# A change to a kernel

A Trainium2 kernel in raw Bass. Each change is traced through the code before it is run; then its result is given, and at the end why.

## The inputs

From the reference program:

~~~python
kernel_name = 'mk_rec_standalone_d1_rec_r8_645f4d'
~~~

The reference program's inputs, by name, type and shape:

~~~text
r_dense_x: float32 [512, 13]
r_sparse_x: int32 [512, 26]
L0_rec_emb: float32 [26, 6250, 128]
L0_rec_bw0: float32 [13, 512]
L0_rec_bb0: float32 [512]
L0_rec_bw1: float32 [512, 256]
L0_rec_bb1: float32 [256]
L0_rec_bw2: float32 [256, 128]
L0_rec_bb2: float32 [128]
L0_rec_tw0: float32 [479, 1024]
L0_rec_tb0: float32 [1024]
L0_rec_tw1: float32 [1024, 1024]
L0_rec_tb1: float32 [1024]
L0_rec_tw2: float32 [1024, 512]
L0_rec_tb2: float32 [512]
L0_rec_tw3: float32 [512, 256]
L0_rec_tb3: float32 [256]
L0_rec_tw4: float32 [256, 1]
L0_rec_tb4: float32 [1]
~~~

## The kernel

This version passes the check below.

~~~python
from contextlib import ExitStack
import numpy as np
import concourse.bass as bass
from concourse import mybir
from concourse.alu_op_type import AluOpType as ALU
F32 = mybir.dt.float32
F32R = mybir.dt.float32r
I32 = mybir.dt.int32
U32 = mybir.dt.uint32
ACT = mybir.ActivationFunctionType
P = 128
BATCH, DENSE = 512, 13
CHUNKS = BATCH // P
TABLES, VOCAB, DIM = 26, 6250, 128
FEATS = TABLES + 1
QUAD = 32
HALVES = 2
HALF = P // HALVES
PER_GATHER = P // HALF
GATHERS = TABLES // PER_GATHER
LOT = 4
LOTS = -(-GATHERS // LOT)
QUADS = P // QUAD
PAIR_COLS = QUAD + FEATS
GROUPS = HALF // QUADS
BANKS = 4
BANK_GROUPS = GROUPS // BANKS
SET = 11
LAST = FEATS - 2 * SET
HOPS = (SET - 1) // 2
SET_COLS = SET - 1
PAIR_TILES = 3
PAIR_ROWS = [SET * SET, 2 * SET * LAST + (LAST - 1) * (LAST - 1), 2 * SET * HOPS]
TILE_ROWS = [PAIR_ROWS[0], PAIR_ROWS[1], PAIR_ROWS[2] + 1]
PINS = [16, 32, 32]
B0, B1, B2 = 512, 256, 128
T0, T1, T2, T3 = 1024, 1024, 512, 256
NB = 512
TOP_ROWS = T1 + T2 + 2 * T3
LO_COLS = 256
SMALL = 8
def pair_order():
    def within(base, flat):
        return base + flat // SET_COLS, base + flat % SET_COLS
    across = [(SET + n, m) for n in range(SET) for m in range(SET)]
    last = [(n, 2 * SET + m) for n in range(2 * SET) for m in range(LAST)]
    last += [(2 * SET + n, 2 * SET + 1 + m) for n in range(LAST - 1) for m in range(LAST - 1)]
    inside = [within(base, n * SET + 1 + h) for base in (0, SET) for n in range(SET_COLS) for h in range(HOPS)]
    inside += [within(base, SET_COLS * SET_COLS + HOPS + h) for base in (0, SET) for h in range(HOPS)]
    return [across, last, inside]
def pair_weights(w, bias):
    out = np.zeros((PAIR_TILES, P, w.shape[1]), w.dtype)
    placed = set()
    for i, rows in enumerate(pair_order()):
        for row, (n, m) in enumerate(rows):
            a, b = max(n, m), min(n, m)
            if a != b and (a, b) not in placed:
                placed.add((a, b))
                out[i, row] = w[DIM + a * (a - 1) // 2 + b]
    assert len(placed) == FEATS * (FEATS - 1) // 2
    out[PAIR_TILES - 1, PAIR_ROWS[PAIR_TILES - 1]] = bias
    return out
def by_partition(w):
    k, n = w.shape
    return np.ascontiguousarray(w.reshape(k // P, P, n).transpose(1, 0, 2).reshape(P, k // P * n))
def flat(ap, offset, dims):
    return bass.AP(tensor=ap.tensor, offset=offset, ap=dims)
def after(eng, sem, count):
    if count > 0:
        eng.wait_ge(sem, count)
def rec_kernel(nc, x_turned, sparse, emb, bw, small, w0_bot, w0_pairs, w1, w2, w3_in, top_rows, scratch, out):
    with ExitStack() as ctx:
        def sb(name, shape, dt=F32, scope=ctx):
            return scope.enter_context(nc.sbuf_tensor(name, shape, dt))
        def sem(name):
            return ctx.enter_context(nc.semaphore(name))
        w0h = sb("w0h", [P, PAIR_TILES, T0], F32R)
        w1h = sb("w1h", [P, T0 // P, T1], F32R)
        w2h = sb("w2h", [P, T1 // P, T2], F32R)
        with ExitStack() as early:
            w0r = sb("w0r", [P, PAIR_TILES, T0], F32, early)
            w1r = sb("w1r", [P, T0 // P, T1], F32, early)
            w2r = sb("w2r", [P, T1 // P, T2], F32, early)
        w0l = sb("w0l", [P, PAIR_TILES, T0], F32R)
        w1l = sb("w1l", [P, T0 // P, T1], F32R)
        w2l = sb("w2l", [P, T1 // P, T2], F32R)
        bot_part = sb("bot_part", [P, CHUNKS - 1, T0])
        small_in = sb("small_in", [P, SMALL])
        c0, c1, c2, bias4 = small_in[:, 0:4], small_in[:, 4:6], small_in[:, 6:7], small_in[0:1, 7:8]
        ident = sb("ident", [P, P])
        botT = sb("botT", [P, BATCH])
        rows = sb("rows", [P, HALVES * GATHERS, DIM])
        featT = sb("featT", [P, HALVES, HALF, QUAD])
        pairs = sb("pairs", [P, PAIR_TILES, P])
        index = sb("index", [P, CHUNKS, HALVES * GATHERS], U32)
        with ExitStack() as early:
            x0T = sb("x0T", [DENSE, BATCH], F32, early)
            h1T = sb("h1T", [P, B1 // P, BATCH], F32, early)
            v0 = sb("v0", [DENSE, B0], F32, early)
        w3h = sb("w3h", [P, T2 // P, T3], F32R)
        with ExitStack() as early:
            w3r = sb("w3r", [P, T2 // P, T3], F32, early)
        w3l = sb("w3l", [P, T2 // P, T3], F32R)
        with ExitStack() as early:
            index_raw = sb("index_raw", [P, CHUNKS, HALVES * GATHERS], I32, early)
            index_tmp = sb("index_tmp", [P, CHUNKS, HALVES * GATHERS], F32, early)
            index_base = sb("index_base", [P, CHUNKS, HALVES * GATHERS], I32, early)
            v1 = sb("v1", [P, B0 // P, B1], F32, early)
            v2 = sb("v2", [P, B1 // P, B2], F32, early)
            h0T = sb("h0T", [P, B0 // P, BATCH], F32, early)
        dots = sb("dots", [P, FEATS, HALF])
        y2h = sb("y2h", [P, T2 // P, P], F32R)
        y2l = sb("y2l", [P, T2 // P, P], F32R)
        top = sb("top", [P, TOP_ROWS])
        bias1, bias2 = top[:, 0:T1], top[:, T1:T1 + T2]
        bias3, w4 = top[:, T1 + T2:T1 + T2 + T3], top[:, T1 + T2 + T3:TOP_ROWS]
        with ExitStack() as early:
            botTh = sb("botTh", [P, BATCH], F32R, early)
            botTl = sb("botTl", [P, BATCH], F32R, early)
        y_evac = sb("y_evac", [P, 2, NB])
        with ExitStack() as early:
            wbh = sb("wbh", [P, T0], F32R, early)
            wbr = sb("wbr", [P, T0], F32, early)
        with ExitStack() as early:
            sb("wbh_again", [P, T0], F32R, early)
            wbl = sb("wbl", [P, T0], F32R, early)
        y_split = sb("y_split", [P, 2, 2, NB], F32R)
        yh, yl = y_split[:, :, 0, :], y_split[:, :, 1, :]
        xh = sb("xh", [P, PAIR_TILES, P], F32R)
        xl = sb("xl", [P, PAIR_TILES, P], F32R)
        ident_r = xl[:, 0, :]
        y3 = y_evac[:, 1, 0:T3]
        y4c = sb("y4c", [P, 1])
        y4 = sb("y4", [1, P])
        def banks(name, n=1):
            return ctx.enter_context(nc.psum_tensor(name, [P, n * NB], F32))[:]
        acc = [banks("acc0"), banks("acc1")]
        turned = [banks("turned0"), banks("turned1")]
        feat = banks("feat", BANKS)
        def feat_bank(j):
            return feat[:, j * NB:(j + 1) * NB]
        def acc_of(c, half):
            return acc[half]
        bottom_banks = acc + [feat_bank(2), feat_bank(3)]
        s_sparse, s_dense, s_small, s_w3, s_top, s_one = map(
            sem, ("sparse_in", "dense_in", "small_in", "w3_in", "top_rows_in", "ones_set"))
        s_v = [sem(f"bottom_weights{i}_in") for i in range(3)]
        s_base, s_ident0, s_ident, s_chain, s_index, s_pad = map(
            sem, ("index_base_set", "ident_zero", "ident_set", "index_chain", "index_ready", "pad_set"))
        s_wh, s_wb, s_wl, s_identr = map(sem, ("weight_hi", "weight_hi_in_psum", "weight_lo_halves", "ident_rounded"))
        s_l0b, s_h0, s_l1b, s_h1, s_l2b, s_bot = map(
            sem, ("bot0_done", "h0_ready", "bot1_done", "h1_ready", "bot2_done", "botT_ready"))
        s_gather = [sem(f"gathered{j}") for j in range(HALVES * LOTS)]
        s_ft, s_fa, s_fd, s_fb = map(sem, ("lot_turned", "lot_copied_act", "lot_copied_dve", "bot_feature_copied"))
        s_z, s_za, s_zd = map(sem, ("dots_done", "dots_copied_act", "dots_copied_dve"))
        s_scr = [sem(f"scratch{h}_written") for h in range(HALVES)]
        s_pin = [[sem(f"half{h}_pairs{i}_in") for i in range(PAIR_TILES)] for h in range(HALVES)]
        s_bh, s_bl, s_pre, s_prea, s_pred = map(
            sem, ("bot_hi", "bot_lo", "bot_part_done", "bot_part_copied_act", "bot_part_copied_dve"))
        s_xhp, s_xlp = map(sem, ("pairs_hi", "pairs_lo"))
        s_l = [sem(f"layer{i}_done") for i in range(4)]
        s_e = [sem(f"layer{i}_copied") for i in range(3)]
        s_t = [sem(f"layer{i}_turned") for i in range(3)]
        s_yh = [sem(f"layer{i}_hi") for i in range(2)]
        s_yl = [sem(f"layer{i}_lo") for i in range(2)]
        s_w3h, s_w3l, s_y2h, s_y2l, s_y3, s_y4c, s_l4, s_y4, s_out = map(
            sem, ("w3_hi", "w3_lo", "y2_hi", "y2_lo", "layer3_copied", "layer4_sum", "layer4_turned", "out_ready",
                  "out_written"))
        def two(w, k):
            return w[:, k:k + 2, :].rearrange("p k n -> p (k n)")
        pieces, sources = [(wbr[:], wbh[:], wbl[:])], [w0_bot]
        for i in range(PAIR_TILES):
            pieces.append((w0r[:, i, :], w0h[:, i, :], w0l[:, i, :]))
            sources.append(w0_pairs[i])
        for k in range(T0 // P):
            pieces.append((w1r[:, k, :], w1h[:, k, :], w1l[:, k, :]))
            sources.append(w1[k * P:(k + 1) * P, :])
        UPPER = len(pieces)
        NEAR = UPPER - 2
        for k in range(0, T1 // P, 2):
            pieces.append((two(w2r, k), two(w2h, k), two(w2l, k)))
            sources.append(w2[:, k * T2:(k + 2) * T2])
        total = len(pieces)
        s_piece = [sem(f"weights{n}_in") for n in range(total)]
        PARTS = 2 * (CHUNKS - 1)
        part_banks = [turned[g % 2] for g in range(PARTS)]
        def bot_part_out(eng, copy, g, done):
            eng.wait_ge(s_pre, g + 1)
            copy(bot_part[:, g // 2, g % 2 * NB:(g % 2 + 1) * NB], part_banks[g]).then_inc(done, 1)
        def layer3_block(c):
            return (feat_bank(0) if c == CHUNKS - 1 else turned[0])[:, 0:T3]
        def y2_half(y2, half):
            return y2[:, 2 * half:2 * half + 2, :].rearrange("p k b -> p (k b)")
        def lot_size(j):
            return min(LOT, GATHERS - LOT * j)
        def lot_out(h, j):
            n = PER_GATHER * lot_size(j)
            at = 1 + PER_GATHER * LOT * j
            return (featT[:, h, :, at:at + n].rearrange("d b n -> d n b"),
                    feat_bank(j)[:, 0:n * HALF].rearrange("d (n b) -> d n b", b=HALF))
        GROUP_COLS = NB // BANK_GROUPS
        def dot_quadrant(h, q):
            at = q * GROUPS
            block_ = feat[QUAD * q:QUAD * q + FEATS, :].rearrange("n (g c) -> n c g", c=GROUP_COLS)
            return dots[HALF * h:HALF * h + FEATS, :, at:at + GROUPS], block_[:, q * FEATS:(q + 1) * FEATS, :]
        def dots_free(eng, c, h):
            after(eng, s_pin[h][0], PINS[0] * c)
            after(eng, s_pin[h][1], PINS[1] * c)
            after(eng, s_scr[h], 32 * c)
        def products(h, n0, ns, m0, ms):
            return dots[HALF * h + n0:HALF * h + n0 + ns, m0:m0 + ms, :]
        def pair_rows(h, i, row, n):
            return pairs[row:row + n, i, h * HALF:(h + 1) * HALF]
        def across_out(eng, c, h):
            eng.wait_ge(s_za, HALVES * c + h + 1)
            eng.wait_ge(s_zd, HALVES * c + h + 1)
            after(eng, s_xlp, PAIR_TILES * c)
            eng.dma_start(pair_rows(h, 0, 0, PAIR_ROWS[0]), products(h, SET, SET, 0, SET)).then_inc(s_pin[h][0], 16)
        FIRST_PACED = 36
        block = ctx.enter_context(nc.Block())
        @block.sync
        def _(sp):
            sp.dma_start(index_raw[:], sparse).then_inc(s_sparse, 16)
            sp.dma_start(x0T[:], x_turned).then_inc(s_dense, 16)
            sp.dma_start(v0[:], bw[0]).then_inc(s_v[0], 16)
            def load_piece(n):
                sp.dma_start(pieces[n][0], sources[n]).then_inc(s_piece[n], 16)
            sp.dma_start(v1[:], bw[1]).then_inc(s_v[1], 16)
            sp.dma_start(v2[:], bw[2]).then_inc(s_v[2], 16)
            for n in range(UPPER):
                load_piece(n)
            def pairs_back(c, h):
                sp.wait_ge(s_za, HALVES * c + h + 1)
                sp.wait_ge(s_zd, HALVES * c + h + 1)
                after(sp, s_pin[h][2], PINS[2] * c)
                for t in range(2):
                    sp.dma_start(scratch[h, t], products(h, t * SET, SET, t * SET, SET_COLS)).then_inc(s_scr[h], 16)
                after(sp, s_xlp, PAIR_TILES * c)
                if (c, h) == (0, 0):
                    sp.wait_ge(s_one, 1)
                both = 2 * SET * LAST
                sp.dma_start(pair_rows(h, 1, 0, both), products(h, 0, 2 * SET, 2 * SET, LAST)).then_inc(s_pin[h][1], 16)
                sp.dma_start(pair_rows(h, 1, both, PAIR_ROWS[1] - both),
                             products(h, 2 * SET, LAST - 1, 2 * SET + 1, LAST - 1)).then_inc(s_pin[h][1], 16)
                sp.wait_ge(s_scr[h], 32 * (c + 1))
                base = h * 2 * SET * SET_COLS
                main = 2 * SET_COLS * HOPS
                sp.dma_start(pair_rows(h, 2, 0, main),
                             flat(scratch, (base + 1) * HALF,
                                  [[SET * HALF, 2 * SET_COLS], [HALF, HOPS], [1, HALF]])).then_inc(s_pin[h][2], 16)
                sp.dma_start(pair_rows(h, 2, main, 2 * HOPS),
                             flat(scratch, (base + SET_COLS * SET_COLS + HOPS) * HALF,
                                  [[SET * SET_COLS * HALF, 2], [HALF, HOPS], [1, HALF]])).then_inc(s_pin[h][2], 16)
            def write_out(c):
                sp.wait_ge(s_y4, c + 1)
                sp.dma_start(flat(out, c * P, [[P, 1], [1, P]]), y4[:]).then_inc(s_out, 16)
            for c in range(CHUNKS):
                for h in range(HALVES):
                    pairs_back(c, h)
                if c == 0:
                    for n in range(UPPER, total):
                        load_piece(n)
                    sp.wait_ge(s_bot, 1)
                    sp.dma_start(w3r[:].rearrange("p k n -> p (k n)"), w3_in).then_inc(s_w3, 16)
                    sp.dma_start(top[:], flat(top_rows, 0, [[0, P], [1, TOP_ROWS]])).then_inc(s_top, 16)
                else:
                    write_out(c - 1)
            write_out(CHUNKS - 1)
            sp.wait_ge(s_out, 16 * CHUNKS)
        @block.gpsimd
        def _(pool):
            for t in range(PER_GATHER):
                pool.iota(index_base[t * HALF:(t + 1) * HALF], pattern=[[0, CHUNKS * HALVES], [PER_GATHER * VOCAB, GATHERS]],
                          base=t * VOCAB, channel_multiplier=0).then_inc(s_base, 1)
            pool.wait_ge(s_base, PER_GATHER)
            pool.memset(ident[:], 0.0).then_inc(s_ident0, 1)
            pool.wait_ge(s_ident0, 1)
            pool.affine_select(out=ident[:], in_=ident[:], compare_op=ALU.not_equal, fill=1.0, base=0,
                               pattern=[[-1, P]], channel_multiplier=1).then_inc(s_ident, 1)
            table = emb.rearrange("t v d -> (t v) d")
            def fill_pace(g):
                if g == 14:
                    pool.wait_ge(s_wb, 6)
                if g == 16:
                    pool.wait_ge(s_h1, B1 // P)
                if g == 18:
                    pool.wait_ge(s_ft, LOTS)
                if g == 20:
                    pool.wait_ge(s_z, 1)
                if g == 24:
                    pool.wait_ge(s_ft, LOTS + 1)
                if g == 26:
                    pool.wait_ge(s_ft, LOTS + 2)
                if g == 29:
                    pool.wait_ge(s_ft, 2 * LOTS)
                if g == 31:
                    pool.wait_ge(s_z, 2)
            def chunk_pace(c, i):
                lots = HALVES * LOTS * (c + 1)
                if c == 0 and i == 1:
                    pool.wait_ge(s_ft, lots + 1)
                if c > 0 and i == 0:
                    pool.wait_ge(s_l[2], 2 * c - 1)
                if c > 0 and i == 1:
                    pool.wait_ge(s_l[2], 2 * c)
                if i == 3:
                    pool.wait_ge(s_l[0], 2 * c + 1)
                if c > 0 and i == 5:
                    pool.wait_ge(s_l[3], c)
                if i == 6:
                    pool.wait_ge(s_t[0], 2 * c + 1)
                if i == 8:
                    pool.wait_ge(s_t[0], 2 * c + 2)
                if i == 10:
                    pool.wait_ge(s_ft, lots + 2)
                if i == 12:
                    pool.wait_ge(s_ft, lots + LOTS)
                if i == 15:
                    pool.wait_ge(s_z, 2 * c + 3)
                if i == 17:
                    pool.wait_ge(s_l[1], 2 * c + 1)
                if i == 18:
                    pool.wait_ge(s_ft, lots + LOTS + 2)
                if i == 19:
                    pool.wait_ge(s_ft, lots + 2 * LOTS)
                if i == 21:
                    pool.wait_ge(s_l[1], 2 * c + 2)
                if i == 22:
                    pool.wait_ge(s_z, 2 * c + 4)
                if i == 24:
                    pool.wait_ge(s_t[1], 2 * c + 2)
            def pace(g):
                if g < FIRST_PACED:
                    fill_pace(g)
                else:
                    chunk_pace((g - FIRST_PACED) // (HALVES * GATHERS), (g - FIRST_PACED) % (HALVES * GATHERS))
            def gather_lot(c, h, j):
                after(pool, s_ft, HALVES * LOTS * (c - 1) + LOTS * h + j + 1)
                for g in range(LOT * j, LOT * j + lot_size(j)):
                    i = h * GATHERS + g
                    pace(c * HALVES * GATHERS + i)
                    pool.indirect_dma_start(
                        rows[:, i, :], None, table,
                        bass.IndirectOffsetOnAxis(ap=index[:, c, i:i + 1], axis=0)).then_inc(s_gather[LOTS * h + j], 16)
            for c in range(CHUNKS):
                for h in range(HALVES):
                    pool.wait_ge(s_index, min(HALVES * c + h, 2) + 1)
                    for j in range(LOTS):
                        gather_lot(c, h, j)
        @block.scalar
        def _(act):
            act.dma_start(small_in[:], small).then_inc(s_small, 16)
            def weight_hi(n):
                raw, hi, _ = pieces[n]
                act.wait_ge(s_piece[n], 16)
                nc.scalar.copy(hi, raw).then_inc(s_wh, 1)
            def feature_lot(c, h, j):
                act.wait_ge(s_ft, LOTS * (HALVES * c + h) + j + 1)
                nc.scalar.copy(*lot_out(h, j)).then_inc(s_fa, 1)
            def dots_out(c, h):
                dots_free(act, c, h)
                act.wait_ge(s_z, HALVES * c + h + 1)
                nc.scalar.copy(*dot_quadrant(h, 0))
                nc.scalar.copy(*dot_quadrant(h, 1)).then_inc(s_za, 1)
                across_out(act, c, h)
            def split_hi(layer, c, half):
                act.wait_ge(s_t[layer], 2 * c + half + 1)
                nc.scalar.activation(yh[:, half, :], turned[half][:], ACT.Relu).then_inc(s_yh[layer], 1)
            def pairs_hi(c, i):
                for h in range(HALVES):
                    act.wait_ge(s_pin[h][i], PINS[i] * (c + 1))
                after(act, s_l[0], 2 * c)
                nc.scalar.copy(xh[0:TILE_ROWS[i], i, :], pairs[0:TILE_ROWS[i], i, :]).then_inc(s_xhp, 1)
            def layer2_out(c, half):
                act.wait_ge(s_t[2], 2 * c + half + 1)
                nc.scalar.activation(y2_half(y2h, half), turned[half][:, 0:T2 // 2], ACT.Relu).then_inc(s_y2h, 1)
            def layer4_out(c):
                act.wait_ge(s_l4, c + 1)
                after(act, s_out, 16 * c)
                nc.scalar.activation(y4[:], turned[1][0:1, 0:P], ACT.Relu,
                                     bias=bias4).then_inc(s_y4, 1)
            def bottom0(o):
                act.wait_ge(s_l0b, o + 1)
                nc.scalar.activation(h0T[:, o, :], bottom_banks[o][:], ACT.Relu,
                                     bias=c0[:, o:o + 1]).then_inc(s_h0, 1)
            def bottom1(o):
                act.wait_ge(s_l1b, o + 1)
                nc.scalar.activation(h1T[:, o, :], turned[o][:], ACT.Relu, bias=c1[:, o:o + 1]).then_inc(s_h1, 1)
            def bottom2():
                act.wait_ge(s_l2b, 1)
                nc.scalar.activation(botT[:], turned[0][:], ACT.Relu, bias=c2).then_inc(s_bot, 1)
            def bottom2_hi():
                act.wait_ge(s_bot, 1)
                nc.scalar.copy(botTh[:], botT[:]).then_inc(s_bh, 1)
            act.wait_ge(s_small, 16)
            for o in range(B0 // P):
                bottom0(o)
            act.wait_ge(s_ident, 1)
            nc.scalar.copy(ident_r, ident[:]).then_inc(s_identr, 1)
            for n in range(0, 5):
                weight_hi(n)
            act.wait_ge(s_pad, 1)
            feature_lot(0, 0, 0)
            for n in range(5, 7):
                weight_hi(n)
            for o in range(B1 // P):
                bottom1(o)
            bottom2()
            feature_lot(0, 0, 2)
            bottom2_hi()
            weight_hi(7)
            dots_out(0, 0)
            weight_hi(8)
            feature_lot(0, 1, 0)
            bot_part_out(act, nc.scalar.copy, 0, s_prea)
            weight_hi(9)
            bot_part_out(act, nc.scalar.copy, 2, s_prea)
            weight_hi(NEAR)
            bot_part_out(act, nc.scalar.copy, PARTS - 2, s_prea)
            feature_lot(0, 1, 2)
            bot_part_out(act, nc.scalar.copy, PARTS - 1, s_prea)
            dots_out(0, 1)
            weight_hi(NEAR + 1)
            def chunk(c):
                end = c == CHUNKS - 1
                pairs_hi(c, 0)
                if c > 0:
                    layer2_out(c - 1, 1)
                pairs_hi(c, 1)
                pairs_hi(c, 2)
                if c == 0:
                    feature_lot(1, 0, 0)
                split_hi(0, c, 0)
                if c > 0:
                    layer4_out(c - 1)
                split_hi(0, c, 1)
                if c > 0 and not end:
                    feature_lot(c + 1, 0, 0)
                if c == 0:
                    weight_hi(UPPER)
                    act.wait_ge(s_w3, 16)
                    nc.scalar.copy(w3h[:], w3r[:]).then_inc(s_w3h, 1)
                if not end:
                    feature_lot(c + 1, 0, 2)
                    if c == 0:
                        weight_hi(UPPER + 1)
                    dots_out(c + 1, 0)
                    if c == 0:
                        weight_hi(UPPER + 2)
                    feature_lot(c + 1, 1, 0)
                    if c == 0:
                        weight_hi(UPPER + 3)
                    feature_lot(c + 1, 1, 2)
                split_hi(1, c, 0)
                if not end:
                    dots_out(c + 1, 1)
                split_hi(1, c, 1)
                layer2_out(c, 0)
            for c in range(CHUNKS):
                chunk(c)
            layer2_out(CHUNKS - 1, 1)
            layer4_out(CHUNKS - 1)
        @block.vector
        def _(dve):
            nc.vector.memset(pairs[96:P, :, :], 1.0).then_inc(s_one, 1)
            dve.wait_ge(s_sparse, 16)
            def indices(n, part):
                raw, tmp = part(index_raw), part(index_tmp)
                nc.vector.tensor_scalar(tmp, raw, 0.0, float(VOCAB), ALU.is_lt, ALU.mult).then_inc(s_chain, 1)
                dve.wait_ge(s_chain, 3 * n + 1)
                nc.vector.tensor_tensor(tmp, tmp, raw, ALU.add).then_inc(s_chain, 1)
                dve.wait_ge(s_chain, 3 * n + 2)
                nc.vector.tensor_scalar(tmp, tmp, 0.0, float(VOCAB - 1), ALU.max, ALU.min).then_inc(s_chain, 1)
                dve.wait_ge(s_base, PER_GATHER)
                dve.wait_ge(s_chain, 3 * n + 3)
                nc.vector.tensor_tensor(part(index), tmp, part(index_base), ALU.add).then_inc(s_index, 1)
            indices(0, lambda t: t[:, 0, 0:GATHERS])
            indices(1, lambda t: t[:, 0, GATHERS:])
            indices(2, lambda t: t[:, 1:, :])
            nc.vector.memset(featT[:, :, :, FEATS:QUAD], 0.0).then_inc(s_pad, 1)
            def weight_lo(n):
                raw_, hi, lo = pieces[n]
                for x in range(2):
                    if n < NEAR:
                        cols = slice(x * NB, (x + 1) * NB)
                        dve.wait_ge(s_wb, 2 * n + x + 1)
                        ins = nc.vector.tensor_tensor(lo[:, cols], raw_[:, cols], acc[x], ALU.subtract)
                    else:
                        dve.wait_ge(s_wh, n + 1)
                        for at in range(x * NB, (x + 1) * NB, LO_COLS):
                            cols = slice(at, at + LO_COLS)
                            ins = nc.vector.tensor_tensor(lo[:, cols], raw_[:, cols], hi[:, cols].bitcast(F32),
                                                          ALU.subtract)
                    ins.then_inc(s_wl, 1)
            def feature_lot(c, h, j):
                dve.wait_ge(s_ft, LOTS * (HALVES * c + h) + j + 1)
                nc.vector.tensor_copy(*lot_out(h, j)).then_inc(s_fd, 1)
            def bot_feature(c, h):
                dve.wait_ge(s_bot, 1)
                at = c * P + h * HALF
                nc.vector.tensor_copy(featT[:, h, :, 0].rearrange("d (g s) -> d s g", s=QUADS),
                                      botT[:, at:at + HALF].rearrange("d (s g) -> d s g", s=QUADS)).then_inc(s_fb, 1)
            def dots_out(c, h):
                dots_free(dve, c, h)
                dve.wait_ge(s_z, HALVES * c + h + 1)
                nc.vector.tensor_copy(*dot_quadrant(h, 2))
                nc.vector.tensor_copy(*dot_quadrant(h, 3)).then_inc(s_zd, 1)
            def pairs_lo(c, i):
                dve.wait_ge(s_xhp, PAIR_TILES * c + i + 1)
                n = TILE_ROWS[i]
                nc.vector.tensor_tensor(xl[0:n, i, :], pairs[0:n, i, :], xh[0:n, i, :].bitcast(F32),
                                        ALU.subtract).then_inc(s_xlp, 1)
            def copy_out(layer, c, half):
                if layer == 2:
                    dve.wait_ge(s_l[2], 2 * c + half + 1)
                    cols = slice(half * T2 // 2, (half + 1) * T2 // 2)
                    nc.vector.tensor_tensor(y_evac[:, 0, cols], acc_of(c, half)[:, cols], bias2[:, cols],
                                            ALU.add).then_inc(s_e[2], 1)
                    return
                dve.wait_ge(s_l[layer], 2 * c + half + 1)
                if layer == 0 and c > 0:
                    ins = nc.vector.tensor_tensor(y_evac[:, half, :], acc_of(c, half)[:],
                                                  bot_part[:, c - 1, half * NB:(half + 1) * NB], ALU.add)
                elif layer == 0:
                    ins = nc.vector.tensor_copy(y_evac[:, half, :], acc_of(c, half)[:])
                else:
                    ins = nc.vector.tensor_tensor(y_evac[:, half, :], acc_of(c, half)[:],
                                                  bias1[:, half * NB:(half + 1) * NB], ALU.add)
                ins.then_inc(s_e[layer], 1)
            def split_lo(layer, c, half):
                dve.wait_ge(s_yh[layer], 2 * c + half + 1)
                nc.vector.scalar_tensor_tensor(out=yl[:, half, :], in0=turned[half][:], scalar=0.0,
                                               in1=yh[:, half, :].bitcast(F32), op0=ALU.max,
                                               op1=ALU.subtract).then_inc(s_yl[layer], 1)
            def w3_lo():
                dve.wait_ge(s_w3h, 1)
                for k in range(T2 // P):
                    ins = nc.vector.tensor_tensor(w3l[:, k, :], w3r[:, k, :], w3h[:, k, :].bitcast(F32), ALU.subtract)
                ins.then_inc(s_w3l, 1)
            def layer2_lo(c, half):
                dve.wait_ge(s_y2h, 2 * c + half + 1)
                nc.vector.scalar_tensor_tensor(out=y2_half(y2l, half), in0=turned[half][:, 0:T2 // 2], scalar=0.0,
                                               in1=y2_half(y2h, half).bitcast(F32), op0=ALU.max,
                                               op1=ALU.subtract).then_inc(s_y2l, 1)
            def layer3_out(c):
                dve.wait_ge(s_l[3], c + 1)
                nc.vector.tensor_tensor(y3, layer3_block(c), bias3, ALU.add).then_inc(s_y3, 1)
                dve.wait_ge(s_y3, c + 1)
                nc.vector.scalar_tensor_tensor(out=y3, in0=y3, scalar=0.0, in1=w4, op0=ALU.max, op1=ALU.mult,
                                               accum_out=y4c[:, 0:1]).then_inc(s_y4c, 1)
            for n in range(0, 3):
                weight_lo(n)
            feature_lot(0, 0, 1)
            weight_lo(3)
            weight_lo(4)
            feature_lot(0, 0, 3)
            bot_feature(0, 0)
            bot_feature(0, 1)
            weight_lo(5)
            dve.wait_ge(s_bh, 1)
            nc.vector.tensor_tensor(botTl[:], botT[:], botTh[:].bitcast(F32), ALU.subtract).then_inc(s_bl, 1)
            dots_out(0, 0)
            weight_lo(6)
            bot_part_out(dve, nc.vector.tensor_copy, 1, s_pred)
            weight_lo(7)
            feature_lot(0, 1, 1)
            weight_lo(8)
            bot_part_out(dve, nc.vector.tensor_copy, 3, s_pred)
            weight_lo(9)
            feature_lot(0, 1, 3)
            dots_out(0, 1)
            weight_lo(NEAR)
            def chunk(c):
                end = c == CHUNKS - 1
                pairs_lo(c, 0)
                if c > 0:
                    copy_out(2, c - 1, 1)
                    layer2_lo(c - 1, 0)
                    layer2_lo(c - 1, 1)
                pairs_lo(c, 1)
                pairs_lo(c, 2)
                copy_out(0, c, 0)
                if c > 0:
                    layer3_out(c - 1)
                if c == 0:
                    weight_lo(NEAR + 1)
                split_lo(0, c, 0)
                copy_out(0, c, 1)
                split_lo(0, c, 1)
                if c == 0:
                    weight_lo(UPPER)
                if not end:
                    feature_lot(c + 1, 0, 1)
                    bot_feature(c + 1, 0)
                    feature_lot(c + 1, 0, 3)
                    bot_feature(c + 1, 1)
                    if c == 0:
                        w3_lo()
                    dots_out(c + 1, 0)
                if c == 0:
                    dve.wait_ge(s_top, 16)
                copy_out(1, c, 0)
                if c == 0:
                    weight_lo(UPPER + 1)
                if not end:
                    feature_lot(c + 1, 1, 1)
                    if c == 0:
                        weight_lo(UPPER + 2)
                    feature_lot(c + 1, 1, 3)
                split_lo(1, c, 0)
                copy_out(1, c, 1)
                if not end:
                    dots_out(c + 1, 1)
                if c == 0:
                    weight_lo(UPPER + 3)
                split_lo(1, c, 1)
                copy_out(2, c, 0)
            for c in range(CHUNKS):
                chunk(c)
            copy_out(2, CHUNKS - 1, 1)
            for half in range(2):
                layer2_lo(CHUNKS - 1, half)
            layer3_out(CHUNKS - 1)
        @block.tensor
        def _(pe):
            def turn_lot(c, h, j):
                half = HALVES * c + h
                pe.wait_ge(s_gather[LOTS * h + j], 16 * lot_size(j) * (c + 1))
                if j == 0:
                    after(pe, s_za, half)
                    after(pe, s_zd, half)
                for i in range(lot_size(j)):
                    ins = nc.tensor.transpose(feat_bank(j)[:, i * P:(i + 1) * P],
                                              rows[:, h * GATHERS + LOT * j + i, :], ident[:])
                ins.then_inc(s_ft, 1)
            def dots_of(c, h):
                half = HALVES * c + h
                pe.wait_ge(s_fa, 2 * half + 2)
                pe.wait_ge(s_fd, 2 * half + 2)
                pe.wait_ge(s_fb, half + 1)
                (sample_pairs if half < HALVES * CHUNKS - 1 else single_samples)(h)
            def sample_pairs(h):
                for g in range(GROUPS):
                    for q in range(0, QUADS, 2):
                        samples = featT[:, h, QUADS * g + q:QUADS * g + q + 2, :]
                        at = g * GROUP_COLS + q * FEATS
                        ins = nc.tensor.matmul(
                            feat[QUAD * q:QUAD * q + PAIR_COLS, at:at + 2 * FEATS].rearrange("n (s m) -> n s m", s=2),
                            samples.rearrange("d s n -> d (s n)")[:, 0:PAIR_COLS], samples[:, :, 0:FEATS],
                            start=True, stop=True)
                ins.then_inc(s_z, 1)
            def single_samples(h):
                for g in range(GROUPS):
                    for q in range(QUADS):
                        sample = featT[:, h, QUADS * g + q, 0:FEATS]
                        at = g * GROUP_COLS + q * FEATS
                        ins = nc.tensor.matmul(feat[QUAD * q:QUAD * q + FEATS, at:at + FEATS], sample, sample,
                                               start=True, stop=True)
                ins.then_inc(s_z, 1)
            def product(dst, ah, al, wh, wl, first, end, lo_ready=None):
                nc.tensor.matmul(dst, ah, wh, start=first, stop=False)
                nc.tensor.matmul(dst, ah, wl, start=False, stop=False)
                if lo_ready is not None:
                    pe.wait_ge(*lo_ready)
                return nc.tensor.matmul(dst, al, wh, start=False, stop=end)
            def bot_times_w0(dst, c, half):
                at, cols = slice(c * P, (c + 1) * P), slice(half * NB, (half + 1) * NB)
                return product(dst[:], botTh[:, at], botTl[:, at], wbh[:, cols], wbl[:, cols], True, c > 0)
            def bot_parts(gs):
                for g in gs:
                    after(pe, s_pred if g % 2 else s_prea, g // 2)
                    bot_times_w0(part_banks[g], g // 2 + 1, g % 2).then_inc(s_pre, 1)
            def keep_going(bank, times):
                for _ in range(times):
                    nc.tensor.matmul(bank[:], wbh[:, 0:P], wbh[:, 0:NB], start=True, stop=True)
            def hi_back(n):
                if n == 0:
                    pe.wait_ge(s_identr, 1)
                    pe.wait_ge(s_h0, 2)
                pe.wait_ge(s_wh, n + 1)
                for x in range(2):
                    after(pe, s_wl, 2 * (n - 1) + x + 1)
                    nc.tensor.matmul(acc[x], ident_r, pieces[n][1][:, x * NB:(x + 1) * NB],
                                     start=True, stop=True).then_inc(s_wb, 1)
            def layer0(c, half, k, end=False):
                if half == 0:
                    pe.wait_ge(s_xhp, PAIR_TILES * c + k + 1)
                if (c, half) == (0, 0):
                    pe.wait_ge(s_wl, 2 * (k + 2))
                lo_ready = (s_xlp, PAIR_TILES * c + k + 1) if half == 0 else None
                n = TILE_ROWS[k]
                cols = slice(half * NB, (half + 1) * NB)
                ins = product(acc_of(c, half)[:], xh[0:n, k, :], xl[0:n, k, :], w0h[0:n, k, cols], w0l[0:n, k, cols],
                              k == 0 and c > 0, end, lo_ready)
                if end:
                    ins.then_inc(s_l[0], 1)
            def layer1(c, half, k, lo_ready=None):
                if (c, half) == (0, 0):
                    pe.wait_ge(s_wl, 2 * (1 + PAIR_TILES + k + 1))
                cols = slice(half * NB, (half + 1) * NB)
                src, at = k // 4, slice((k % 4) * P, (k % 4 + 1) * P)
                ins = product(acc_of(c, half)[:], yh[:, src, at], yl[:, src, at], w1h[:, k, cols], w1l[:, k, cols],
                              k == 0, k == T0 // P - 1, lo_ready)
                if k == T0 // P - 1:
                    ins.then_inc(s_l[1], 1)
            def layer2(c, half, ks, lo_ready=None):
                cols = slice(half * T2 // 2, (half + 1) * T2 // 2)
                for k in ks:
                    if c == 0:
                        pe.wait_ge(s_wl, 2 * (UPPER + k // 2 + 1))
                    src, at = k // 4, slice((k % 4) * P, (k % 4 + 1) * P)
                    ins = product(acc_of(c, half)[:, cols], yh[:, src, at], yl[:, src, at],
                                  w2h[:, k, cols], w2l[:, k, cols], k == 0, k == T1 // P - 1, lo_ready)
                    lo_ready = None
                    if k == T1 // P - 1:
                        ins.then_inc(s_l[2], 1)
            def turn(layer, c, half):
                pe.wait_ge(s_e[layer], 2 * c + half + 1)
                if layer == 0 and c == 0 and half == 0:
                    pe.wait_ge(s_prea, PARTS // 2 + 1)
                    pe.wait_ge(s_pred, PARTS // 2 - 1)
                elif layer == 0 and half == 0:
                    after(pe, s_y3, c)
                elif layer == 0:
                    after(pe, s_y4, c)
                for i in range(NB // P):
                    ins = nc.tensor.transpose(turned[half][:, i * P:(i + 1) * P],
                                              y_evac[:, half, i * P:(i + 1) * P], ident[:])
                ins.then_inc(s_t[layer], 1)
            def hi_ready(layer, c, half):
                pe.wait_ge(s_yh[layer], 2 * c + half + 1)
                return s_yl[layer], 2 * c + half + 1
            def turn2(c, half):
                pe.wait_ge(s_e[2], 2 * c + half + 1)
                for i in range(2):
                    at = (2 * half + i) * P
                    ins = nc.tensor.transpose(turned[half][:, i * P:(i + 1) * P],
                                              y_evac[:, 0, at:at + P], ident[:])
                ins.then_inc(s_t[2], 1)
            def layer3_hi(c, half):
                pe.wait_ge(s_y2h, 2 * c + half + 1)
                for k in range(2 * half, 2 * half + 2):
                    nc.tensor.matmul(layer3_block(c), y2h[:, k, :], w3h[:, k, :], start=(k == 0), stop=False)
                    nc.tensor.matmul(layer3_block(c), y2h[:, k, :], w3l[:, k, :], start=False, stop=False)
            def layer3_lo(c, half):
                pe.wait_ge(s_y2l, 2 * c + half + 1)
                for k in range(2 * half, 2 * half + 2):
                    ins = nc.tensor.matmul(layer3_block(c), y2l[:, k, :], w3h[:, k, :], start=False,
                                           stop=(k == T2 // P - 1))
                if half == 1:
                    ins.then_inc(s_l[3], 1)
            def layer3(c):
                if c == 0:
                    pe.wait_ge(s_w3l, 1)
                if c == CHUNKS - 1:
                    layer3_hi(c, 0)
                    turn2(c, 1)
                else:
                    pe.wait_ge(s_y2l, 2 * c + 1)
                    layer3_hi(c, 0)
                layer3_lo(c, 0)
                layer3_hi(c, 1)
                layer3_lo(c, 1)
            def layer4(c):
                pe.wait_ge(s_y4c, c + 1)
                nc.tensor.transpose(turned[1][0:1, 0:P], y4c[:, 0:1], ident[:]).then_inc(s_l4, 1)
            pe.wait_ge(s_dense, 16)
            pe.wait_ge(s_v[0], 16)
            for o in range(B0 // P):
                nc.tensor.matmul(bottom_banks[o][:], v0[:, o * P:(o + 1) * P], x0T[:], start=True,
                                 stop=True).then_inc(s_l0b, 1)
            pe.wait_ge(s_v[1], 16)
            for k in range(B0 // P):
                pe.wait_ge(s_h0, k + 1)
                for o in range(B1 // P):
                    ins = nc.tensor.matmul(turned[o][:], v1[:, k, o * P:(o + 1) * P], h0T[:, k, :],
                                           start=(k == 0), stop=(k == B0 // P - 1))
                    if k == B0 // P - 1:
                        ins.then_inc(s_l1b, 1)
                if k < 3:
                    hi_back(k)
                if k == 1:
                    pe.wait_ge(s_h0, B0 // P)
                    turn_lot(0, 0, 0)
            turn_lot(0, 0, 1)
            hi_back(3)
            pe.wait_ge(s_v[2], 16)
            for k in range(B1 // P):
                pe.wait_ge(s_h1, k + 1)
                ins = nc.tensor.matmul(turned[0][:], v2[:, k, :], h1T[:, k, :], start=(k == 0),
                                       stop=(k == B1 // P - 1))
            ins.then_inc(s_l2b, 1)
            hi_back(4)
            turn_lot(0, 0, 2)
            turn_lot(0, 0, 3)
            hi_back(5)
            dots_of(0, 0)
            hi_back(6)
            pe.wait_ge(s_bh, 1)
            pe.wait_ge(s_bl, 1)
            bot_parts(range(0, 1))
            turn_lot(0, 1, 0)
            bot_parts(range(1, 2))
            hi_back(7)
            turn_lot(0, 1, 1)
            hi_back(8)
            bot_parts(range(2, 4))
            hi_back(9)
            bot_parts(range(4, 6))
            turn_lot(0, 1, 2)
            turn_lot(0, 1, 3)
            pe.wait_ge(s_wl, 2 * (NEAR - 1) + 1)
            keep_going(acc[0], 3)
            dots_of(0, 1)
            for half in range(2):
                pe.wait_ge(s_wl, 2 * (NEAR - 1) + half + 1)
                bot_times_w0(acc_of(0, half), 0, half)
            pe.wait_ge(s_prea, PARTS // 2)
            keep_going(turned[0], 8)
            turn_lot(1, 0, 0)
            def chunk(c):
                end = c == CHUNKS - 1
                layer0(c, 0, 0)
                if c > 0:
                    turn2(c - 1, 1)
                layer0(c, 1, 0)
                if c > 0:
                    layer3(c - 1)
                layer0(c, 0, 1)
                layer0(c, 0, 2, end=True)
                layer0(c, 1, 1)
                turn(0, c, 0)
                if c > 0:
                    layer4(c - 1)
                layer0(c, 1, 2, end=True)
                layer1(c, 0, 0, hi_ready(0, c, 0))
                layer1(c, 0, 1)
                turn(0, c, 1)
                layer1(c, 0, 2)
                if not end:
                    if c > 0:
                        turn_lot(c + 1, 0, 0)
                    turn_lot(c + 1, 0, 1)
                layer1(c, 0, 3)
                layer1(c, 1, 0)
                if not end:
                    turn_lot(c + 1, 0, 2)
                    turn_lot(c + 1, 0, 3)
                layer1(c, 1, 1)
                layer1(c, 1, 2)
                layer1(c, 1, 3)
                layer1(c, 0, 4, hi_ready(0, c, 1))
                layer1(c, 0, 5)
                if not end:
                    dots_of(c + 1, 0)
                layer1(c, 0, 6)
                layer1(c, 0, 7)
                layer1(c, 1, 4)
                if not end:
                    turn_lot(c + 1, 1, 0)
                    turn_lot(c + 1, 1, 1)
                layer1(c, 1, 5)
                turn(1, c, 0)
                if not end:
                    turn_lot(c + 1, 1, 2)
                    turn_lot(c + 1, 1, 3)
                layer1(c, 1, 6)
                layer1(c, 1, 7)
                if not end:
                    dots_of(c + 1, 1)
                layer2(c, 0, range(0, 2), hi_ready(1, c, 0))
                turn(1, c, 1)
                layer2(c, 0, range(2, 4))
                layer2(c, 1, range(0, 4))
                layer2(c, 0, range(4, 8), hi_ready(1, c, 1))
                layer2(c, 1, range(4, 6))
                turn2(c, 0)
                layer2(c, 1, range(6, 8))
            for c in range(CHUNKS):
                chunk(c)
            layer3(CHUNKS - 1)
            layer4(CHUNKS - 1)
def kernel(**inputs):
    import concourse.bacc as bacc
    from concourse.bass_utils import run_bass_kernel_spmd as run
    nc = bacc.Bacc("TRN2", target_bir_lowering=False, num_devices=1)
    bw = [np.ascontiguousarray(inputs["L0_rec_bw%d" % i]) for i in range(3)]
    bb = [np.ascontiguousarray(inputs["L0_rec_bb%d" % i]) for i in range(3)]
    tw = [np.ascontiguousarray(inputs["L0_rec_tw%d" % i]) for i in range(5)]
    tb = [np.ascontiguousarray(inputs["L0_rec_tb%d" % i]) for i in range(5)]
    sparse = np.ascontiguousarray(inputs["r_sparse_x"])
    small = np.zeros((P, SMALL), np.float32)
    for at, column in ((0, bb[0]), (4, bb[1]), (6, bb[2])):
        small[:, at:at + column.size // P] = column.reshape(-1, P).T
    small[:, 7] = tb[4][0]
    arrays = {
        "in_x_turned": np.ascontiguousarray(np.asarray(inputs["r_dense_x"]).T),
        "in_sparse": np.ascontiguousarray(
            sparse.reshape(CHUNKS, HALVES, QUADS, GROUPS, GATHERS, PER_GATHER).transpose(5, 3, 2, 0, 1, 4)
            .reshape(P, CHUNKS * HALVES * GATHERS)),
        "in_emb": np.ascontiguousarray(inputs["L0_rec_emb"]),
        "in_bw0": bw[0], "in_bw1": by_partition(bw[1]), "in_bw2": by_partition(bw[2]),
        "in_small": small,
        "in_w0_bot": np.ascontiguousarray(tw[0][0:DIM]), "in_w0_pairs": pair_weights(tw[0], tb[0]),
        "in_w1": tw[1], "in_w2": by_partition(tw[2]), "in_w3": by_partition(tw[3]),
        "in_top_rows": np.concatenate([tb[1], tb[2], tb[3], tw[4].reshape(-1)]),
    }
    aps = {}
    for name, a in arrays.items():
        aps[name] = nc.dram_tensor(name, a.shape, mybir.dt.from_np(a.dtype), kind="ExternalInput").ap()
    scratch = nc.dram_tensor("pair_scratch", (HALVES, 2, SET, SET_COLS, HALF), F32, kind="Internal").ap()
    out = nc.dram_tensor("out_y", (BATCH, 1), F32, kind="ExternalOutput").ap()
    rec_kernel(nc, aps["in_x_turned"], aps["in_sparse"], aps["in_emb"], [aps["in_bw%d" % i] for i in range(3)],
               aps["in_small"], aps["in_w0_bot"], aps["in_w0_pairs"], aps["in_w1"], aps["in_w2"], aps["in_w3"],
               aps["in_top_rows"], scratch, out)
    result = run(nc, [arrays], core_ids=[0])
    return result.results[0]["out_y"]
~~~

## The check

Each version is built for the chip and then run in the instruction-level simulator with its race detector on. The run must end, and the outputs must be finite and agree with the reference within bounds. A version can fail by a data race, a semaphore race, a deadlock, NaN or inf, wrong values, a read of memory that it has not written, or a refusal by the build. The simulator fills memory that was never written with NaN and refuses most reads of bytes that still belong to an earlier tile.

## Change 1, to the kernel above

~~~diff
--- before.py
+++ after.py
@@ -450,8 +450,10 @@
                     feature_lot(c + 1, 1, 0)
                     if c == 0:
                         weight_hi(UPPER + 3)
+                        split_hi(1, c, 0)
                     feature_lot(c + 1, 1, 2)
-                split_hi(1, c, 0)
+                if c > 0:
+                    split_hi(1, c, 0)
                 if not end:
                     dots_out(c + 1, 1)
                 split_hi(1, c, 1)
@@ -604,15 +606,20 @@
                     weight_lo(UPPER + 1)
                 if not end:
                     feature_lot(c + 1, 1, 1)
-                    if c == 0:
-                        weight_lo(UPPER + 2)
+                if c == 0:
+                    split_lo(1, c, 0)
+                    copy_out(1, c, 1)
+                    weight_lo(UPPER + 2)
                     feature_lot(c + 1, 1, 3)
-                split_lo(1, c, 0)
-                copy_out(1, c, 1)
-                if not end:
+                    weight_lo(UPPER + 3)
                     dots_out(c + 1, 1)
-                if c == 0:
-                    weight_lo(UPPER + 3)
+                else:
+                    if not end:
+                        feature_lot(c + 1, 1, 3)
+                    split_lo(1, c, 0)
+                    copy_out(1, c, 1)
+                    if not end:
+                        dots_out(c + 1, 1)
                 split_lo(1, c, 1)
                 copy_out(2, c, 0)
             for c in range(CHUNKS):
@@ -670,9 +677,9 @@
                 for g in gs:
                     after(pe, s_pred if g % 2 else s_prea, g // 2)
                     bot_times_w0(part_banks[g], g // 2 + 1, g % 2).then_inc(s_pre, 1)
-            def keep_going(bank, times):
+            def keep_going(bank, times, w=wbh):
                 for _ in range(times):
-                    nc.tensor.matmul(bank[:], wbh[:, 0:P], wbh[:, 0:NB], start=True, stop=True)
+                    nc.tensor.matmul(bank[:], w[:, 0:P], w[:, 0:NB], start=True, stop=True)
             def hi_back(n):
                 if n == 0:
                     pe.wait_ge(s_identr, 1)
@@ -861,21 +868,36 @@
                     turn_lot(c + 1, 1, 1)
                 layer1(c, 1, 5)
                 turn(1, c, 0)
-                if not end:
+                if c == 0:
+                    layer1(c, 1, 6)
+                    layer1(c, 1, 7)
+                    layer2(c, 0, range(0, 2), hi_ready(1, c, 0))
                     turn_lot(c + 1, 1, 2)
+                    layer2(c, 0, range(2, 4))
                     turn_lot(c + 1, 1, 3)
-                layer1(c, 1, 6)
-                layer1(c, 1, 7)
-                if not end:
+                    pe.wait_ge(s_e[1], 2 * c + 2)
+                    layer2(c, 1, range(0, 2))
                     dots_of(c + 1, 1)
-                layer2(c, 0, range(0, 2), hi_ready(1, c, 0))
-                turn(1, c, 1)
-                layer2(c, 0, range(2, 4))
-                layer2(c, 1, range(0, 4))
+                    turn(1, c, 1)
+                    layer2(c, 1, range(2, 4))
+                else:
+                    if not end:
+                        turn_lot(c + 1, 1, 2)
+                        turn_lot(c + 1, 1, 3)
+                    layer1(c, 1, 6)
+                    layer1(c, 1, 7)
+                    if not end:
+                        dots_of(c + 1, 1)
+                    layer2(c, 0, range(0, 2), hi_ready(1, c, 0))
+                    turn(1, c, 1)
+                    layer2(c, 0, range(2, 4))
+                    layer2(c, 1, range(0, 4))
                 layer2(c, 0, range(4, 8), hi_ready(1, c, 1))
                 layer2(c, 1, range(4, 6))
                 turn2(c, 0)
                 layer2(c, 1, range(6, 8))
+                if c == 0:
+                    keep_going(acc_of(1, 0), 5, w0h[:, 0, :])
             for c in range(CHUNKS):
                 chunk(c)
             layer3(CHUNKS - 1)
~~~

### Trace

1. The diff in order, without judgement.
   - ACT, chunk 0: `split_hi(1, c, 0)` moves ahead of `feature_lot(1, 1, 2)`. It reads `turned[0]`, writes `yh[:, 0]`, waits on `s_t[1]` and increments `s_yh[1]`. Later chunks are unchanged.
   - DVE, chunk 0: after `feature_lot(1,1,1)` come `split_lo(1,0,0)`, `copy_out(1,0,1)`, `weight_lo(UPPER+2)`, `feature_lot(1,1,3)`, `weight_lo(UPPER+3)`, `dots_out(1,1)`, `split_lo(1,0,1)`. The else branch keeps the old order.
   - PE: `keep_going` gains a parameter `w=wbh`.
   - PE, chunk 0: layer 1's k=6,7 and layer 2's first steps come before the lots. A new `pe.wait_ge(s_e[1], 2)` appears. `dots_of(1,1)` and `turn(1,0,1)` move later.
   - PE, end of chunk 0: `keep_going(acc_of(1, 0), 5, w0h[:, 0, :])` writes the bank `acc[0]`.

2. ACT hunk: does `split_hi(1,0,0)` overwrite `yh[:, 0]` while layer 1 still reads it? `src = k // 4`, so `yh[:, 0]` serves k=0..3. PE issues `layer1(0,1,3)` well before `turn(1,0,0)`, and `layer1(0,1,5..7)` use `src` 1. The ACT instruction waits for `s_t[1] >= 1`, raised by the last transpose of `turn(1,0,0)`. The Trainium skill (TensorE page) states that matmuls start and complete in program order, so the earlier readers are done. The corresponding `yl[:, 0]` write waits for `s_yh[1] >= 1`, which follows.

3. Second half: `split_hi(1,0,1)` waits for `s_t[1] >= 2`. `turn(1,0,1)` now follows layer 1's k=7 by several groups, so all readers of `yh[:, 1]` precede it. It writes `turned[1]`, whose layer 0 readers were ACT and DVE. PE had waited for `s_yh[0] >= 2` and `s_yl[0] >= 2` before `layer1(0,0,4)`. Both reads are closed.

4. Accumulator banks. `layer2(0,0,0:2)` writes `acc[0][:, 0:256]` with `start` at k=0. The layer 1 result there was copied before `s_e[1]` reached 1, which `turn(1,0,0)` waits for. `layer2(0,1,0:2)` writes `acc[1][:, 256:512]`. Previously `turn(1,0,1)` supplied the needed wait; it now comes afterwards. The question is whether DVE can still be reading `acc[1]`. The added `pe.wait_ge(s_e[1], 2 * c + 2)` is a wait for 2, the increment of `copy_out(1,0,1)`. The read of that bank is finished. While DVE performs it, PE is in `acc[0]` or a feature bank, so there is no collision.

5. DVE buffers. `copy_out(1,0,1)` writes `y_evac[:, 1]`, formerly read by `turn(0,0,1)`. DVE had executed `split_lo(0,0,1)` after `s_yh[0] >= 2`, which follows `s_t[0] >= 2`. `copy_out(2,0,0)` writes `y_evac[:, 0, 0:256]`, read by `turn(1,0,0)`; `split_lo(1,0,0)` already implies `s_t[1] >= 1`. No overlap remains.

6. Weight readiness. Layer 2 k=0,1 wait for `2 * (UPPER + 1)`, met by `weight_lo(UPPER)`. k=2,3 wait for `2 * (UPPER + 2)`, met by `weight_lo(UPPER + 1)`, before the first moved split. k=4,5 need piece `UPPER+2` and k=6,7 piece `UPPER+3`, both issued by DVE before `split_lo(1,0,1)`. The matching `weight_hi` calls precede ACT's moved split, and the order of `s_wl` and `s_wh` increments stays by piece number.

7. Is there a cycle among PE, ACT and DVE?
   - PE `turn(1,0,0)` needs `s_e[1] >= 1`, issued before any changed DVE line. It lets ACT's `split_hi` go, which lets DVE's `split_lo` go.
   - `copy_out(1,0,1)` needs `s_l[1] >= 2`, raised at `layer1(0,1,7)`, which PE issues without new waits.
   - PE's `layer2(0,0,0:2)` needs `s_yh[1] >= 1` and `s_yl[1] >= 1`. Both are available without lots 2 and 3.
   - `turn_lot(1,1,2)` raises `s_ft` to 15, for ACT. `turn_lot(1,1,3)` raises it to 16, for DVE after `copy_out(1,0,1)` and one weight piece.
   - `dots_of(1,1)` has half=3 and needs `s_fa >= 8`, `s_fd >= 8`, `s_fb >= 4`; each is reached.
   - It raises `s_z` to 4. Both `dots_out(1,1)` run, and ACT's `across_out` needs `s_zd >= 4`, which DVE gives before `split_lo(1,0,1)`. ACT then reaches `split_hi(1,0,1)`, while PE has issued `turn(1,0,1)` without needing it.
   No edge points back.

8. Pool paces. Lot (1,1,2) is gathers 47..50, i=11..14, with the wait `s_ft >= 12` at i=12. Lot (1,1,3) is gather 51, i=15, with `s_z >= 3`. Both counts are reached before the moved lots. Later, i=18 needs `s_ft >= 14`, i=19 needs 16, i=21 needs `s_l[1] >= 2`, i=22 needs `s_z >= 4`, and i=24 needs `s_t[1] >= 2`. Gathers 62 and 63 need `s_l[2]` of 1 and 2. PE produces all of these inside chunk 0 without a lot of chunk 2. `rows` reuse remains guarded by `s_ft` in `gather_lot`.

9. Feature banks. `turn_lot(1,1,2)` and `(1,1,3)` write banks 2 and 3. The waits at j=0, `s_za` and `s_zd >= 3`, came in `turn_lot(1,1,0)`. The next writer, `turn_lot(2,0,0)` in chunk 1, waits for 4. Delayed lots therefore meet no outstanding reader.

10. The filler matmuls. `w0h[:, 0, :]` is an F32R view `[128, 1024]`, sliced to 128 and 512 columns; the output is one full bank. `pair_weights` starts from zeros, so rows 121..127 are written too, by the DMA and then by `weight_hi(1)`. PE already waited for that piece. `w0h` is allocated in the outer scope, unlike `wbh`, whose space `y_split` takes over.
    Does the filler destroy layer 2's half 0 in `acc[0]`? `turn2(0,0)` first waits for `s_e[2] >= 1`, raised by `copy_out(2,0,0)` after reading it. `copy_out(2,0,1)` reads `acc[1]`, untouched. `layer0(1,0,0)` has `k == 0 and c > 0` true, so its `start` overwrites the filler values.

11. Chunks 1 and 2 take the else branches, which reproduce the former order on all three engines; chunk 3 skips the lots as before. Each semaphore keeps its incrementing engine and per-chunk count.

12. Forecast: no fault found. The riskiest new access is `layer2(0,1,0:2)` into `acc[1]` ahead of `turn(1,0,1)`, closed by the added wait on `s_e[1]`; next is the filler in `acc[0]`, closed by the wait inside `turn2(0,0)`. The version should finish with right values.

Verdict before the run: it passes the check (chance of passing: 93 in 100).

### Result

The version passed the check. It also gave the right result on a Trainium2 chip.

## Why change 1 passed

A near version failed with a data race:

~~~text
PsumBankConflict: PSUM bank conflict (core 0): PE WRITE(acc1) and the earlier DVE READ(acc1) both use PSUM bank 1, partitions 0-31, and nothing orders them: the earlier instruction is DVE instruction #84 and engine PE is only synchronized with DVE instructions through #83.
Prior Instruction I-1000 : DVE TensorTensor wait:S[layer1_done]>=2 out=[dt.float32@y_evac_set+512:[[1024, 128], [1, 512]]] in=[dt.float32@acc1_set:[[512, 128], [1, 512]], dt.float32@top_set+512:[[2048, 128], [1, 512]]] op=AluOpType.add  update:S[layer1_copied]++1
[cut]
~~~

From that version to this one:

~~~diff
--- before.py
+++ after.py
@@ -678,7 +678,7 @@
                     after(pe, s_pred if g % 2 else s_prea, g // 2)
                     bot_times_w0(part_banks[g], g // 2 + 1, g % 2).then_inc(s_pre, 1)
-            def keep_going(bank, times):
+            def keep_going(bank, times, w=wbh):
                 for _ in range(times):
-                    nc.tensor.matmul(bank[:], wbh[:, 0:P], wbh[:, 0:NB], start=True, stop=True)
+                    nc.tensor.matmul(bank[:], w[:, 0:P], w[:, 0:NB], start=True, stop=True)
             def hi_back(n):
                 if n == 0:
@@ -876,4 +876,5 @@
                     layer2(c, 0, range(2, 4))
                     turn_lot(c + 1, 1, 3)
+                    pe.wait_ge(s_e[1], 2 * c + 2)
                     layer2(c, 1, range(0, 2))
                     dots_of(c + 1, 1)
@@ -896,4 +897,6 @@
                 turn2(c, 0)
                 layer2(c, 1, range(6, 8))
+                if c == 0:
+                    keep_going(acc_of(1, 0), 5, w0h[:, 0, :])
             for c in range(CHUNKS):
                 chunk(c)
~~~

The weakest place is `layer2(c, 1, range(0, 2))` in chunk 0. It writes `acc[1]` columns 256 to 511, and `copy_out(1, 0, 1)` on DVE reads the whole of that bank. In the passing kernel `turn(1,c,1)` stood before every `layer2(c, 1, ...)`, and its `pe.wait_ge(s_e[layer], 2 * c + half + 1)` gave `s_e[1] >= 2`. The change moves that turn behind `range(0, 2)` and `dots_of(c + 1, 1)`. What now holds the order is `pe.wait_ge(s_e[1], 2 * c + 2)`, a wait for 2.

The near version lacks this wait. Its message names a PE write of `acc1` and DVE instruction #84, a `TensorTensor` with `layer1_done>=2` that increments `layer1_copied`: this is `copy_out(1, 0, 1)`. PE was ordered only through #83, likely `split_lo(1, 0, 0)`, known to PE through `s_yl[1] >= 1` in `hi_ready(1, c, 0)`. The PE instruction is not named; by the code it is likely the first matmul of `layer2(0, 1, range(0, 2))`.

The deciding rule is in the message and the Trainium skill's PSUM page: two engines must be ordered per bank and quadrant. The filler in `acc[0]` is closed separately, since `turn2(0, 0)` waits for `s_e[2] >= 1` and `layer0(1, 0, 0)` starts with `start` true.

The trace in hindsight. The forecast was right. Step 4 decided it: it saw that the moved `turn(1,0,1)` had supplied the wait on `acc[1]`, and that the added wait for 2 replaces it. Two details are loose, and neither changes the forecast. Step 9 calls `turn_lot(2,0,0)` the next writer of the feature banks, but `dots_of(1,1)` writes all four first, guarded by its waits for `s_fa >= 8` and `s_fd >= 8`. Step 3 puts the wait for `s_yl[0] >= 2` before `layer1(0,0,4)`, but it stands inside it, before its last matmul, which is still ahead of `turn(1,0,1)`. The recount agrees: lots 15 and 16 on `s_ft`, `s_fa` and `s_fd` of 8, gathers 47 to 51 at i=11 to 15, and 121 rows in tile 0. No step rested on left-out lines. The simulator's pass settles the cycle question of step 7 and the paces of step 8 for this build; the separate chip run gave the right result.

To carry over. When a PE transpose is moved behind a matmul group, check whether the semaphore wait inside it also protected the PSUM bank which that group overwrites, and find the line that now orders the other engine's last read of the bank.
